# A change to a kernel

A Trainium2 kernel in raw Bass. Each change is traced through the code before it is run; then its result is given, and at the end why.

## The inputs

From the reference program:

~~~python
kernel_name = 'mk_perceiver_d1_seqx_r8_75bda9'
~~~

The reference program's inputs, by name, type and shape:

~~~text
x: float32 [16, 64, 128]
ctx_1024: float32 [16, 1601, 128]
L0_xattn_ln1_g: float32 [128]
L0_xattn_ln1_b: float32 [128]
L0_xattn_ln2_g: float32 [128]
L0_xattn_ln2_b: float32 [128]
L0_xattn_Wq: float32 [128, 1024]
L0_xattn_Wkv: float32 [128, 2048]
L0_xattn_Wo: float32 [1024, 128]
L0_attn_Wq: float32 [256, 128]
L0_attn_Wk: float32 [256, 128]
L0_attn_Wv: float32 [256, 128]
L0_attn_Wo: float32 [128, 256]
L0_attn_lq1: float32 [16, 8]
L0_attn_lk1: float32 [16, 8]
L0_attn_lq2: float32 [16, 8]
L0_attn_lk2: float32 [16, 8]
L0_attn_rms_scale: float32 [16]
L0_ffn_gate_w: float32 [8, 128]
L0_ffn_gate_b: float32 [8]
L0_ffn_expert_w: float32 [8, 128, 128]
L0_ffn_expert_b: float32 [8, 128]
~~~

## The kernel

This version passes the check below. Parts that the changes do not touch are left out, as marked.

~~~python
import concourse.bass as bass
from concourse import mybir
from contextlib import ExitStack
F32 = mybir.dt.float32
F16 = mybir.dt.float16
BF16 = mybir.dt.bfloat16
ALU = mybir.AluOpType
ACT = mybir.ActivationFunctionType
AX = mybir.AxisListType
B, NQ, D = 16, 64, 128
NCTX = 1601
H, DH = 16, 64
COLS = H * NQ
FULL = NCTX // 128
REST = NCTX - FULL * 128
TILES = FULL + 1
UNITS = TILES + 1
LAT = TILES
HALF = COLS // 2
GROUPS = 4
# ... lines 21 to 26 left out
SH, SD = 16, 8
NE = 8
class Turn:
    def __init__(self, off):
        self.off = off
    def plus(self, d):
        return Turn(self.off + d)
    def times(self, per, add=0):
        return per * self.off + add
class Signal:
    def __init__(self, sem, per=1):
        self.sem, self.per = sem, per
# ... lines 39 to 59 stand in the diff
    for u, (early, late) in enumerate(PLAN):
        order += early + ([("ol", 0), ("ol", 1)] if u == LATENTS_AT else []) + late
# ... lines 62 to 72 stand in the diff
              lq1, lk1, lq2, lk2, rms_scale, gate_w, gate_b, expert_w, expert_b, out):
    es = ExitStack()
    with es:
        def sb(name, shape, dt=F32):
            return es.enter_context(nc.sbuf_tensor(name, shape, dt))
        def sem(name, per=1):
            return Signal(es.enter_context(nc.semaphore(name)), per)
        ident = sb("ident", [128, 128])
        ident16 = sb("ident16", [128, 128], F16)
        ones = sb("ones", [128, 128])
        ones16 = sb("ones16", [1, 64], F16)
        rcol = sb("rcol", [128, 8])
# ... lines 85 to 97 left out
        q_hi = [part(2048 * p, 1024, F16) for p in range(2)]
        q_lo = [part(2048 * p + 1024, 1024, F16) for p in range(2)]
        p_hi = [part(4096 + 1024 * k, 512, F16) for k in range(NPB)]
        p_lo = [part(4608 + 1024 * k, 512, F16) for k in range(NPB)]
# ... lines 102 to 108 left out
        G_hi = sb("G_hi", [128, H, 256], F16)
        G_lo = sb("G_lo", [128, H, 256], F16)
        WO_hi = sb("WO_hi", [128, H, 256], F16)
        WO_lo = sb("WO_lo", [128, H, 256], F16)
# ... lines 113 to 115 left out
        lx = sb("lx", [NQ, B, D])
        lk_hi = sb("lk_hi", [NQ, B, D], F16)
        lk_lo = sb("lk_lo", [NQ, B, D], F16)
        lT = sb("lT", [128, B * NQ])
        lT_hi = sb("lT_hi", [128, B * NQ], F16)
        lT_lo = sb("lT_lo", [128, B * NQ], F16)
        cT_hi = [sb(f"cT_hi{p}", [128, NQ], F16) for p in range(2)]
        cT_lo = [sb(f"cT_lo{p}", [128, NQ], F16) for p in range(2)]
        ck_hi = [sb(f"ck_hi{p}", [NQ, D], F16) for p in range(2)]
        ck_lo = [sb(f"ck_lo{p}", [NQ, D], F16) for p in range(2)]
        raw = [sb(f"raw{p}", [128, TILES, D]) for p in range(2)]
        xk = [sb(f"xk{p}", [128, 2, TILES, D], F16) for p in range(2)]
        xk_hi, xk_lo = ([xk[p][:, k] for p in range(2)] for k in range(2))
        xT_hi = [sb(f"xT_hi{p}", [128, TILES * 128], F16) for p in range(2)]
        xT_lo = [sb(f"xT_lo{p}", [128, TILES * 128], F16) for p in range(2)]
        srow = sb("srow", [1, COLS])
        attnT = sb("attnT", [128, B * NQ])
        st = sb("st", [128, 16, 6])
        sm = sb("sm", [128, 8, 16])
        stc = sb("stc", [128, TILES, 6])
        smc = sb("smc", [128, 8, TILES])
        mhalf = sb("mhalf", [128, 16])
        mx = sb("mx", [128, 8, 4])
        m16 = sb("m16", [128, 8], F16)
        xres = raw[0][:, 0:TB, :]
        hn = raw[1][:, 0:TB, :]
        hT = xk[0][:].rearrange("p k t d -> p (k t d)")[:, 0:2 * B * NQ].bitcast(F32)
# ... lines 143 to 162 left out
        o_hi = lT[:].bitcast(F16).rearrange("p (c n) -> p c n", c=2)
        o_lo = ew[:].rearrange("p e o -> p (e o)").bitcast(F16).rearrange("p (c n) -> p c n", c=2)
        eb = sb("eb", [NE, 128])
        inv_dram = nc.dram_tensor("inv_dram", (2, COLS), F32, kind="Internal").ap()
        S = es.enter_context(nc.psum_tensor("S", [128, 4, 512], F32))
        OA = es.enter_context(nc.psum_tensor("OA", [128, 2, 512], F32))
        WW = es.enter_context(nc.psum_tensor("WW", [128, 2, 512], F32))
        W = [WW[:, k, :] for k in range(2)]
# ... lines 171 to 190 left out
        var_rdy = sem("var_rdy")
        rstd_rdy = sem("rstd_rdy")
        rstd_ctx = sem("rstd_ctx")
        lat_rdy = sem("lat_rdy")
        lat_t = sem("lat_t")
        lat_cp = sem("lat_cp")
        lat_hi = sem("lat_hi")
        lat_lo = sem("lat_lo")
        rstd_step = sem("rstd_step")
        s_done = sem("s_done", UNITS)
        e_done = sem("e_done", UNITS)
        lo_done = sem("lo_done", UNITS)
# ... lines 203 to 212 stand in the diff
        inv_row = sem("inv_row", 16)
        rb_in = sem("rb_in", 16)
        o_normed = sem("o_normed", 2)
        o_hi_done = sem("o_hi_done", 2)
        o_split = sem("o_split", 2)
        stats_ok = sem("stats_ok")
        normed = sem("normed")
        split_hi = sem("split_hi", GROUPS)
        split = sem("split", GROUPS)
        curT = sem("curT")
        curk = sem("curk")
        m16_done = sem("m16_done")
        srow_done = sem("srow_done")
        dve_step = sem("dve_step", 4)
# ... lines 227 to 230 left out
        def load_raw(sp, turn):
            p = turn.off % 2
            b = turn.times(1)
            first, last = ctx_in[b:b + 1, 0:FULL * 128, :], ctx_in[b:b + 1, FULL * 128:NCTX, :]
            sp.dma_start(raw[p][:, 0:FULL, :],
                         first.rearrange("o (p t) d -> p (o t) d", t=FULL)).then_inc(ld_raw[p].sem, 16)
            sp.dma_start(raw[p][0:REST, FULL, :],
                         last.rearrange("o p d -> p (o d)")).then_inc(ld_raw[p].sem, 16)
        FOLDS = 3 * H // 2
        fold_banks = [W[0][:, 0:256], W[1][:, 0:256], OA[:, 0, 0:256], OA[:, 1, 0:256]]
# ... lines 241 to 252 left out
            nc.vector.tensor_scalar(c(0), c(4), half, None, ALU.mult)
            link(nc.vector.tensor_tensor(c(5), c(2), c(2), ALU.mult))
            link(nc.vector.scalar_tensor_tensor(c(6), c(5), 32.0, c(3), ALU.mult, ALU.add))
            return nc.vector.tensor_scalar(c(7), c(6), 1.0 / D, EPS, ALU.mult, ALU.add)
        def bn(turn, t):
            r = rows_of(t)
            return nc.vector.bn_stats(stc[0:r, t, :], raw[turn.off % 2][0:r, t, :])
        def token_group(t, turn, g):
            if g < 3:
                return t[turn.off % 2][:, 4 * g:4 * g + 4, 1:D]
            return t[turn.off % 2][0:REST, FULL:TILES, 1:D]
        def raw_loaded(turn):
# ... lines 265 to 270 stand in the diff
            sp.wait_ge(den_inv.sem, den_inv.upto(turn))
            row = inv_dram[turn.off % 2]
            sp.dma_start(row.rearrange("(p j) -> p j", j=8), rinv[:]).then_inc(inv_row.sem, 16)
            sp.wait_ge(inv_row.sem, landed(turn))
            sp.dma_start(rb[:], row.rearrange("(o n) -> o n", o=1).to_broadcast([128, COLS])).then_inc(rb_in.sem, 16)
        def denominators(eng, vec, turn):
            eng.wait_ge(oa_free.sem, oa_free.upto(turn))
            eng.wait_ge(free["ol"].sem, free["ol"].upto(turn, 1))
            vec.tensor_tensor(srow[:], o_sb[0:1, 0, :], o_sb[0:1, 1, :], ALU.add).then_inc(srow_done.sem, 1)
        def normalise_outputs(eng, vec, turn):
            for k in range(2):
                cols = slice(k * HALF, (k + 1) * HALF)
                eng.wait_ge(rb_in.sem, landed(turn))
# ... lines 284 to 322 left out
        LAST = Turn(B - 1)
        LAST_OUT = {("pj", 0): OA[:, 0, :]}
        EARLY = TB - 1
        X1_AT, H_AT = 7, 12
        PJ_TILE, X1_TILE, H_TILE = 1, 2, 3
        def early_bank(k):
            return W[k][:, 0:128 * (4 if k == 0 else EARLY - 4)]
        def early_x1(pe):
            for k in range(2):
                for t in range(4 * k, min(4 * k + 4, EARLY)):
                    ins = nc.tensor.transpose(W[k][:, 128 * (t % 4):128 * (t % 4) + 128],
                                              attnT[:, 128 * t:128 * t + 128], ident[:])
            ins.then_inc(ta["x1t"].sem, 1)
        def early_variances(dve, link):
            wait(dve, "x1t", Turn(0))
            dve.wait_ge(ld_res.sem, 16)
            dve.wait_ge(split.sem, split.upto(LAST, GROUPS - 1))
# ... lines 340 to 344 left out
        def early_columns(pe):
            wait(pe, "h", Turn(0))
            for k in range(2):
                for t in range(4 * k, min(4 * k + 4, EARLY)):
                    ins = nc.tensor.transpose(W[k][:, 128 * (t % 4):128 * (t % 4) + 128], hn[:, t, :], ident[:])
            ins.then_inc(ta["ht"].sem, 1)
        def early_columns_out(act):
            wait(act, "ht", Turn(0))
            act.wait_ge(pv_done.sem, pv_done.upto(LAST.plus(-1), TILES - 1))
            for k in range(2):
                w = 128 * (4 if k == 0 else EARLY - 4)
                ins = nc.scalar.copy(hT[:, 512 * k:512 * k + w], early_bank(k))
            ins.then_inc(ta["hcopy"].sem, 1)
        def inverse_deviation(pool, n):
            pool.wait_ge(var_rdy.sem, n + 1)
            w = B if n < 2 else (EARLY if n == 2 else TB)
# ... lines 361 to 417 left out
        def small_weights_scalar(act, g):
# ... lines 419 to 423 left out
            if g == 0:
                ins = nc.scalar.copy(wqkT[:].rearrange("p k c n -> p (k c n)"), w)
            if g == 1:
                act.wait_ge(rms_rdy.sem, 1)
                nc.scalar.copy(wvaT[:], w[:, 0:256])
                ins = nc.scalar.activation(woaT[:].rearrange("p c n -> p (c n)"), w[:, 256:512], ACT.Copy,
                                           scale=rmsc[:])
            if g == 2:
                ins = nc.scalar.copy(gwT[:], w[:, 0:NE])
# ... lines 433 to 445 left out
        def side_out(item, turn):
            if turn is LAST and item in LAST_OUT:
                return LAST_OUT[item]
            return W[BANK[item]]
        def reciprocals(dve, turn):
            dve.wait_ge(den_col.sem, landed(turn))
# ... lines 452 to 454 left out
        def tail_vector(dve, link):
            def last_residual():
                wait(dve, "x1t", Turn(1))
                x_ = xres[:, EARLY, :]
                link(nc.vector.tensor_tensor(x_, OA[:, 1, 256:384], x_, ALU.add))
                variances(link, range(EARLY, TB))
            def keys(t, src):
# ... lines 462 to 464 left out
                k_ = src.rearrange("p (c n) -> p c n", c=2).unsqueeze(2).to_broadcast([128, 2, 4, 128])
                p_ = pick[:].unsqueeze(1).to_broadcast([128, 2, 4]).unsqueeze(3).to_broadcast([128, 2, 4, 128])
                nc.vector.tensor_tensor(Kx[t.off % 2][:], k_, p_, ALU.mult).then_inc(ta["kx"].sem, 1)
            def maxima(t, k):
                dve.wait_ge(ta["scores"].sem, ta["scores"].upto(t, k))
                src = S[:, 2 * k:2 * k + 2, :].rearrange("p g (k m) -> p (g k) m", m=64)
                nc.vector.tensor_reduce(amx[:, 16 * k:16 * k + 16], src, AX.X, ALU.max).then_inc(ta["max"].sem, 1)
# ... lines 472 to 474 left out
                nc.vector.tensor_tensor(E[t.off % 2][:, 2 * k:2 * k + 2].rearrange("p g c k (a m) -> p (g c k a) m", a=2),
                                        src, bc(amx[:, 16 * k:16 * k + 16], 64), ALU.subtract)\
# ... lines 477 to 518 left out
            for n in range(TB):
# ... lines 520 to 523 left out
                if n + 2 < TB:
                    keys(t.plus(2), W[0][:, 256:512])
# ... lines 526 to 542 left out
            link(nc.vector.tensor_tensor(L(0), W[0][:, 0:64].rearrange("p (t e) -> p t e", t=TB),
                                         gbias[:].unsqueeze(1).to_broadcast([128, TB, NE]), ALU.add))
            def largest(src, dst, tmp, mxi, m2i):
                link(nc.vector.tensor_reduce(g1[:, mxi, :], src, AX.X, ALU.max))
                link(nc.vector.tensor_tensor(tmp, src, bc(g1[:, mxi, :], NE), ALU.is_equal))
# ... lines 548 to 561 left out
            for t in range(TB):
# ... lines 563 to 567 left out
                nc.vector.tensor_tensor(xb[:, t, :], W[t % 2][:, 0:128], xres[:, t, :], ALU.add).then_inc(ex_b.sem, 1)
# ... lines 569 to 599 left out
        def tail_scalar(act, outputs_of_last, outputs_high, projected):
            def queries(t, src):
                wait(act, "projqk", t)
                nc.scalar.copy(Qs[t.off % 2][:].rearrange("p c n -> p (c n)"), src).then_inc(ta["q"].sem, 1)
            def values(t, src):
# ... lines 605 to 609 left out
                v = src.rearrange("p (j h d) -> p j h d", j=2, h=SH)
                for a in range(2):
                    r = slice(64 * a, 64 * a + 64)
                    ins = nc.scalar.copy(Vb[t.off % 2][r, :, :, a, 0:2 * SD], v[r])
# ... lines 614 to 618 left out
            def weights(t, r):
# ... lines 620 to 622 left out
                nc.scalar.copy(ET[t.off % 2][:, r].rearrange("p h n -> p (h n)"), OA[:, r % 2, :])\
                  .then_inc(ta["et_out"].sem, 1)
            def columns_out(t):
                wait(act, "oct_t", t)
                nc.scalar.copy(OcT[:].rearrange("p c n -> p (c n)"), OA[:, 0, 0:256]).then_inc(ta["oct"].sem, 1)
# ... lines 628 to 633 left out
            for n in range(TB):
                t = Turn(n)
                if n + 2 < TB:
                    queries(t.plus(2), W[0][:, 0:256])
                if n + 1 < TB:
                    values(t.plus(1), W[1])
# ... lines 640 to 654 left out
                if n == H_TILE:
                    wait(act, "ht", Turn(1))
                    nc.scalar.copy(hT[:, 128 * EARLY:128 * TB], OA[:, 0, 256:384]).then_inc(ta["hcopy"].sem, 1)
            columns_out(Turn(TB - 1))
            wait(act, "h2t", Turn(0))
            nc.scalar.copy(hT[:], S[:, 0:2, :].rearrange("p a n -> p (a n)")).then_inc(ta["h2copy"].sem, 1)
# ... lines 661 to 663 left out
            nc.scalar.copy(gT[:], OA[0:NE, :, :].rearrange("p a n -> p (a n)")).then_inc(ta["gt"].sem, 1)
        def tail_tensor(pe, side_item, weigh):
# ... lines 666 to 710 left out
            def weigh_values(t):
                wait(pe, "vb", t)
                for r in range(4):
                    pe.wait_ge(ta["et_out"].sem, ta["et_out"].upto(t, r))
                    for h in range(4):
                        c, n = h // 2, 2 * r + h % 2
                        for j in range(2):
                            ins = mm(W[c][64 * j:64 * j + 64, 2 * VW * n:2 * VW * n + 2 * VW],
# ... lines 719 to 732 left out
            pe.wait_ge(lo_done.sem, lo_done.upto(LAST, LAT - 1))
            project(Turn(0), S[:, 0, :])
            project_values(Turn(0), S[:, 1, :])
            weigh(LAST, TILES - 1)
            weigh(LAST, LAT)
            project(Turn(1), S[:, 2, :])
            self_scores(Turn(0))
            for n in range(TB):
# ... lines 741 to 743 left out
                if n == 0:
                    pe.wait_ge(oa_free.sem, oa_free.upto(LAST))
                    pe.wait_ge(free["ol"].sem, free["ol"].upto(LAST, 1))
                else:
                    wait(pe, "t12", t.plus(-1))
                if n + 2 < TB:
                    project(t.plus(2), W[0])
                if n + 1 < TB:
                    project_values(t.plus(1), W[1])
                if n > 1:
                    wait(pe, "x2", t.plus(-2))
                if n == PJ_TILE + 1:
                    pe.wait_ge(free["pj"].sem, free["pj"].upto(LAST))
# ... lines 757 to 780 left out
                if n == PJ_TILE:
                    side_item(("pj", 0), LAST)
# ... lines 783 to 791 left out
            for t in range(TB):
                ins = mm(W[0][:, NE * t:NE * t + NE], hT[:, 128 * t:128 * t + 128], gwT[:], start=True, stop=True)
# ... lines 794 to 800 left out
            def expert_bias(t):
                if t >= 2:
                    pe.wait_ge(ex_b.sem, t - 1)
                mm(W[t % 2][:, 0:128], gT[:, 128 * t:128 * t + 128], eb[:], start=True, stop=True)\
# ... lines 805 to 820 left out
        def _(sp):
            with nc.allow_non_contiguous_dma(reason="columns of gains and biases"):
                for k, v in enumerate((ln1_g, ln1_b, ln2_g, ln2_b)):
                    sp.dma_start(gb[:, k:k + 1], v.rearrange("(p o) -> p o", o=1)).then_inc(ld_gb.sem, 16)
                for k, v in enumerate((ln1_g, ln2_g)):
                    sp.dma_start(g0row[0:1, k, :], v[0:1].rearrange("(o n) -> o n", o=1)).then_inc(ld_gb.sem, 16)
            sp.dma_start(lx[:], x.rearrange("b q d -> q b d")).then_inc(ld_x.sem, 16)
            sp.dma_start(wq_sb[:], Wq).then_inc(ld_w.sem, 16)
            sp.dma_start(wkv_sb[:], Wkv).then_inc(ld_w.sem, 16)
            sp.dma_start(wo_sb[:], Wo.rearrange("(n p) d -> p n d", p=128)).then_inc(ld_w.sem, 16)
            load_raw(sp, Turn(0))
            load_raw(sp, Turn(1))
            for k, wt in enumerate((aWq, aWk)):
                sp.dma_start(wqk_sb[:, k], wt.rearrange("(c p) d -> p c d", p=128)).then_inc(ld_a.sem, 16)
            sp.dma_start(wv_sb[:], aWv.rearrange("(c p) d -> p c d", p=128)).then_inc(ld_a.sem, 16)
            sp.dma_start(woa_sb[:], aWo).then_inc(ld_a.sem, 16)
            for k, v in enumerate((lq1, lk1, lq2, lk2)):
                sp.dma_start(lv[:, k, :], v.rearrange("h (o d) -> o (h d)", o=1).to_broadcast([128, 128]))\
                  .then_inc(ld_a.sem, 16)
            with nc.allow_non_contiguous_dma(reason="one scale per row"):
                for h in range(8):
                    sp.dma_start(rmsc[16 * h:16 * h + 16, :], rms_scale.rearrange("(p o) -> p o", o=1))\
                      .then_inc(ld_a.sem, 16)
# ... lines 844 to 854 stand in the diff
                    sp.dma_start(xres[:], x.rearrange("(t j) q d -> (j q) t d", j=2)).then_inc(ld_res.sem, 16)
                if b > 0:
                    inverse_rows(sp, Turn(b - 1))
            inverse_rows(sp, LAST)
            sp.wait_ge(free["pj"].sem, free["pj"].upto(LAST))
            sp.dma_start(ew[:], expert_w.rearrange("e d o -> d e o")).then_inc(ld_ew.sem, 16)
            for t in range(TB):
                done = ex_odd if t % 2 else ex_add
                sp.wait_ge(done.sem, t // 2 + 1)
                sp.dma_start(out[2 * t:2 * t + 2].rearrange("j q d -> (j q) d"), xb[:, t, :]).then_inc(ex_out.sem, 16)
            sp.wait_ge(ex_out.sem, 16 * TB)
        @block.vector
        def _(dve):
            chain = [0]
            def link(ins):
                chain[0] += 1
                ins.then_inc(dve_link.sem, 1)
                dve.wait_ge(dve_link.sem, chain[0])
            def statistics(turn, u):
                if u == 0:
                    dve.wait_ge(ld_raw[turn.off % 2].sem, raw_loaded(turn))
                    if turn.off > 0:
# ... lines 877 to 889 stand in the diff
                if g == 0:
                    dve.wait_ge(normed.sem, normed.upto(turn))
                    if turn.off >= 2:
                        dve.wait_ge(pv_done.sem, pv_done.upto(turn.plus(-2), TILES - 1))
                nc.vector.tensor_copy(token_group(xk_hi, turn, g), token_group(raw, turn, g)).then_inc(split_hi.sem, 1)
            nc.vector.memset(st[:], 0.0)
            nc.vector.memset(stc[:], 0.0)
            nc.vector.memset(ones[:], 1.0)
            link(nc.vector.memset(ones16[:], 1.0))
            dve.wait_ge(consts.sem, 1)
            dve.wait_ge(ld_gb.sem, 96)
            dve.wait_ge(consts.sem, 2)
            for k in range(2):
                ins = nc.vector.tensor_scalar(fold[:, k, :], ident[:], gb[:, 2 * k:2 * k + 1], None, ALU.mult)
            link(ins)
            for k in range(2):
                ins = nc.vector.tensor_scalar(fold[0:1, k, :], ones[0:1, :], g0row[0:1, k, :], -1.0, ALU.mult, ALU.mult)
            link(ins)
            for k in range(2):
                ins = nc.vector.tensor_copy(fold[:, k, 0:1], gb[:, 2 * k + 1:2 * k + 2])
            ins.then_inc(folded.sem, 1)
            dve.wait_ge(ld_x.sem, 16)
            for rnd in range(2):
                for b in range(B):
                    ins = nc.vector.bn_stats(st[0:NQ, b, :], lx[:, b, :])
# ... lines 915 to 921 stand in the diff
                    nc.vector.tensor_reduce(amax[:, 0:1], wvT[:].rearrange("p n c -> p (n c)"), AX.X, ALU.max,
                                            apply_absolute_value=True)
                    nc.vector.tensor_reduce(amax[:, 1:2], wo_sb[:].rearrange("p n c -> p (n c)"), AX.X, ALU.max,
                                            apply_absolute_value=True).then_inc(amax_rdy.sem, 1)
                dve.wait_ge(rstd_rdy.sem, rnd + 1)
                for b in range(B):
                    ins = nc.vector.tensor_scalar(lx[:, b, :], lx[:, b, :], sm[0:NQ, 0, b:b + 1],
                                                  sm[0:NQ, 1, b:b + 1], ALU.subtract, ALU.mult)
                link(ins)
            nc.vector.memset(lx[:, :, 0:1], 1.0).then_inc(lat_rdy.sem, 1)
            dve.wait_ge(amax_all.sem, 1)
# ... lines 933 to 950 left out
            for g in range(GROUPS):
# ... lines 952 to 963 left out
            def queries_low(turn, c):
# ... lines 965 to 967 left out
                nc.vector.tensor_tensor(q_lo[p][:, cols], W[BANK[("q", c)]], q_hi[p][:, cols], ALU.subtract)\
                  .then_inc(free["q"].sem, 1)
            def maxima(turn, n):
                dve.wait_ge(pe_item["m"].sem, pe_item["m"].upto(turn, n))
                r, c = M_ORDER[n]
                if n == 0 and turn.off > 0:
                    dve.wait_ge(m16_done.sem, m16_done.upto(turn.plus(-1)))
                width = 512 if c < 3 else REST + NQ
                nc.vector.tensor_reduce(mx[:, r, c:c + 1], W[BANK[("m", n)]][:, 0:width], AX.X, ALU.max)\
                  .then_inc(free["m"].sem, 1)
                if n == MAXIMA - 1:
                    dve.wait_ge(free["m"].sem, free["m"].upto(turn, n))
                    if turn.off > 0:
                        dve.wait_ge(pe_item["mt"].sem, pe_item["mt"].upto(turn.plus(-1), 1))
                    nc.vector.tensor_reduce(m16[:], mx[:], AX.X, ALU.max, negate=True).then_inc(m16_done.sem, 1)
            def low_part(turn, u):
                r, k = rows_of(u), pbuf(turn, u)
                dve.wait_ge(e_done.sem, e_done.upto(turn, u))
                src = S[0:r, 2 * (u % 2):2 * (u % 2) + 2, :].rearrange("p a n -> p (a n)")
                nc.vector.tensor_tensor(p_lo[k][0:r, :], src, p_hi[k][0:r, :], ALU.subtract)\
                  .then_inc(lo_done.sem, 1)
            def slot(b, prep=True, post=True, stats=True):
                nxt = b.plus(1)
                for u in range(UNITS):
                    if stats:
                        statistics(b.plus(2), u)
                    for kind, k in PLAN[u][0] + PLAN[u][1]:
                        if kind == "q" and prep:
                            queries_low(nxt, k)
                        if kind == "m" and prep:
                            maxima(nxt, k)
                    if u == RECIPROCALS_AT and post:
                        reciprocals(dve, b.plus(-1))
                    if b is LAST and u == X1_AT + 1:
                        early_variances(dve, link)
                    if b is LAST and u == H_AT - 1:
                        normalise_tiles(dve, range(EARLY), 3).then_inc(ta["h"].sem, 1)
                    low_part(b, u)
                    if prep and u < 2:
                        split_high(nxt, 2 * u)
                        split_high(nxt, 2 * u + 1)
            for early, late in PLAN:
# ... lines 1010 to 1017 stand in the diff
                        maxima(Turn(0), k)
                        if k in WO_AFTER:
                            h = WO_AFTER[k]
                            dve.wait_ge(ev_w.sem, FOLDS + H + h + 1)
                            nc.vector.scalar_tensor_tensor(WO_lo[:, h, :], wo_banks[h % 4], wscale[:, 0:1],
                                                           WO_hi[:, h, :], ALU.mult, ALU.subtract)\
                              .then_inc(wo_lo_done.sem, 1)
            lambdas_vector(dve, link)
            slot(Turn(0), post=False)
            for b in range(1, B - 3):
                slot(Turn(b))
            slot(Turn(B - 3))
            slot(Turn(B - 2), stats=False)
            slot(LAST, prep=False, stats=False)
            tail_vector(dve, link)
        @block.gpsimd
        def _(pool):
# ... lines 1035 to 1040 stand in the diff
            nc.gpsimd.affine_select(out=ident[:], in_=ident[:], compare_op=ALU.not_equal, fill=1.0, base=0,
                                    pattern=[[-1, 128]], channel_multiplier=1).then_inc(consts.sem, 1)
            pool.wait_ge(consts.sem, 1)
            nc.gpsimd.tensor_copy(identb[:], ident[:])
            nc.gpsimd.tensor_copy(ident16[:], ident[:]).then_inc(consts.sem, 1)
            nc.gpsimd.affine_select(out=pick16[:], in_=pick16[:], compare_op=ALU.is_ge, fill=0.0, base=0,
                                    pattern=[[-SD, 16]], channel_multiplier=1).then_inc(pool_link.sem, 1)
            pool.wait_ge(pool_link.sem, 3)
            nc.gpsimd.affine_select(out=pick16[:], in_=pick16[:], compare_op=ALU.is_ge, fill=0.0, base=SD - 1,
                                    pattern=[[SD, 16]], channel_multiplier=-1)
            for j in range(2):
                pool.wait_ge(consts.sem, 2 + j)
# ... lines 1053 to 1056 left out
            for p in range(2):
                nc.gpsimd.memset(xk_hi[p][:, :, 0:1], 1.0)
                ins = nc.gpsimd.memset(xk_lo[p][:, :, 0:1], 0.0)
            ins.then_inc(pool_link.sem, 1)
            pool.wait_ge(pool_link.sem, 4)
            def inverse_deviation_ctx(turn):
                pool.wait_ge(stats_ok.sem, stats_ok.upto(turn))
                nc.gpsimd.tensor_tensor(smc[:, 1, :], smc[:, 7, :], mhalf[:, 0:TILES], ALU.pow)\
# ... lines 1065 to 1068 left out
            def split_tokens(turn):
                for g in range(GROUPS):
                    lo, hi, f = token_group(xk_lo, turn, g), token_group(xk_hi, turn, g), token_group(raw, turn, g)
                    pool.wait_ge(split_hi.sem, split_hi.upto(turn, g))
                    nc.gpsimd.tensor_tensor(lo, f, hi, ALU.subtract).then_inc(split.sem, 1)
# ... lines 1074 to 1077 left out
            def current_T(turn):
                p = turn.off % 2
                if turn.off >= 2:
                    pool.wait_ge(s_done.sem, s_done.upto(turn.plus(-2), LAT))
                nc.gpsimd.tensor_copy(cT_hi[p][:], at64(lT_hi, turn))
                nc.gpsimd.tensor_copy(cT_lo[p][:], at64(lT_lo, turn)).then_inc(curT.sem, 1)
            def current_k(turn):
                p = turn.off % 2
                if turn.off >= 2:
                    pool.wait_ge(pv_done.sem, pv_done.upto(turn.plus(-2), LAT))
                nc.gpsimd.tensor_copy(ck_hi[p][:], at_batch(lk_hi, turn))
                nc.gpsimd.tensor_copy(ck_lo[p][:], at_batch(lk_lo, turn)).then_inc(curk.sem, 1)
            def slot(b, prep=True, post=True, stats=True):
                if prep:
# ... lines 1092 to 1115 left out
            for b in range(1, B - 3):
                slot(Turn(b))
            slot(Turn(B - 3))
            slot(Turn(B - 2), stats=False)
            slot(LAST, prep=False, stats=False)
            tail_gpsimd(pool)
        @block.scalar
        def _(act):
            for n in range(FOLDS + H):
                act.wait_ge(pe_w.sem, n + 1)
                if n < FOLDS:
                    hp, kind = n // 3, n % 3
                    dst = (wqT[:, hp, :], wkT[:, hp, :], wvT[:, hp, :])[kind]
                    ins = nc.scalar.copy(dst, fold_bank(n)[:, 128:256] if kind == 0 else fold_bank(n))
# ... lines 1130 to 1132 left out
            def normalise(turn, tiles):
                if tiles[0] == 0:
                    act.wait_ge(rstd_ctx.sem, rstd_ctx.upto(turn))
                x_ = raw[turn.off % 2]
                for t in tiles:
                    r = rows_of(t)
                    ins = nc.scalar.activation(x_[0:r, t, :], x_[0:r, t, :], ACT.Identity, bias=smc[0:r, 2, t:t + 1],
                                               scale=smc[0:r, 1, t:t + 1])
                if tiles[-1] == TILES - 1:
                    ins.then_inc(normed.sem, 1)
            normalise(Turn(0), range(TILES))
            act.wait_ge(lat_cp.sem, 1)
            nc.scalar.copy(lT_hi[:], lT[:]).then_inc(lat_hi.sem, 1)
            act.wait_ge(sigma_rdy.sem, 1)
            for k in range(2):
                h = slice(8 * k, 8 * k + 8)
                nc.scalar.activation(G_hi[:, h].rearrange("p h c -> p (h c)"), G[:, h].rearrange("p h c -> p (h c)"),
                                     ACT.Copy, scale=sigma[:, 1:2]).then_inc(g_hi_rdy.sem, 1)
            def outputs_high(turn, k):
                act.wait_ge(o_normed.sem, o_normed.upto(turn, k))
                cols = slice(k * HALF, (k + 1) * HALF)
                nc.scalar.copy(o_hi[:, :, cols], o_sb[:, :, cols]).then_inc(o_hi_done.sem, 1)
            def queries_high(turn, c):
# ... lines 1156 to 1167 stand in the diff
                  .then_inc(free["mt"].sem, 1)
            def exponentials_high(turn, u):
                r, k = rows_of(u), pbuf(turn, u)
                act.wait_ge(s_done.sem, s_done.upto(turn, u))
                if not (turn.off == 0 and u < NPB):
                    act.wait_ge(pv_done.sem, pv_done.upto(turn, u - NPB))
                src = S[0:r, 2 * (u % 2):2 * (u % 2) + 2, :].rearrange("p a n -> p (a n)")
                nc.scalar.activation(p_hi[k][0:r, :], src, ACT.Exp, scale=sigma[0:r, 0:1])
            def exponentials_full(turn, u):
                r = rows_of(u)
                src = S[0:r, 2 * (u % 2):2 * (u % 2) + 2, :].rearrange("p a n -> p (a n)")
                nc.scalar.activation(src, src, ACT.Exp, scale=sigma[0:r, 0:1]).then_inc(e_done.sem, 1)
            def outputs(turn):
                act.wait_ge(pv_done.sem, pv_done.upto(turn, TILES - 1))
                nc.scalar.copy(o_sb[:, 0, :], OA[:].rearrange("p a n -> p (a n)")).then_inc(oa_free.sem, 1)
            def latent_outputs(turn):
                act.wait_ge(pv_done.sem, pv_done.upto(turn, LAT))
                for k in range(2):
                    nc.scalar.copy(o_sb[:, 1, k * HALF:(k + 1) * HALF], W[BANK[("ol", k)]])\
                      .then_inc(free["ol"].sem, 1)
            def projected(turn):
                act.wait_ge(pe_item["pj"].sem, pe_item["pj"].upto(turn))
                dst = attnT[:, 64 * turn.off:64 * turn.off + 64]
                nc.scalar.activation(dst, side_out(("pj", 0), turn)[:, 0:NQ], ACT.Copy, scale=wscale[:, 1:2])\
                  .then_inc(free["pj"].sem, 1)
            def side_item(item, nxt, old, prep, post):
# ... lines 1194 to 1201 stand in the diff
                    projected(old)
            def slot(b, prep=True, post=True, stats=True):
                nxt, old = b.plus(1), b.plus(-1)
                for u in range(UNITS):
                    early, late = PLAN[u]
                    exponentials_high(b, u)
                    for item in early:
                        side_item(item, nxt, old, prep, post)
                    exponentials_full(b, u)
                    if u == 0 and post:
                        outputs(old)
                    if u == LATENTS_AT and post:
                        latent_outputs(old)
                    if u in OUTPUTS_HIGH_AT and post:
                        outputs_high(old, OUTPUTS_HIGH_AT[u])
                    for item in late:
                        side_item(item, nxt, old, prep, post)
                    if b is LAST and u == H_AT:
                        early_columns_out(act)
                    if stats and u in NORMALISE_AT:
                        normalise(b.plus(2), NORMALISE_AT[u])
            for early, late in PLAN:
                for item in early + late:
# ... lines 1225 to 1234 left out
                    if item == ("m", MAXIMA // 2):
                        normalise(Turn(1), range(TILES))
            slot(Turn(0), post=False)
            for b in range(1, B - 3):
                slot(Turn(b))
            slot(Turn(B - 3))
            slot(Turn(B - 2), stats=False)
            slot(LAST, prep=False, stats=False)
# ... lines 1243 to 1247 left out
        def _(pe):
# ... lines 1249 to 1251 left out
            for n in range(FOLDS):
                hp, kind = n // 3, n % 3
                if n >= 4:
                    pe.wait_ge(ev_w.sem, n - 3)
                w = (wq_sb[:, 128 * hp:128 * hp + 128], wkv_sb[:, 128 * hp:128 * hp + 128],
                     wkv_sb[:, H * DH + 128 * hp:H * DH + 128 * hp + 128])[kind]
# ... lines 1258 to 1265 left out
            for b in range(B):
# ... lines 1267 to 1280 left out
            def bank_free(item, turn):
                if turn is LAST and item in LAST_OUT:
                    return
                bank = BANK[item]
                if bank in last_user:
                    (kind, k), t = last_user[bank]
                    pe.wait_ge(free[kind].sem, free[kind].upto(t, k))
                last_user[bank] = (item, turn)
            def side_item(item, turn):
                kind, k = item
                w, p = side_out(item, turn), turn.off % 2
                bank_free(item, turn)
                if kind == "q":
                    if k == 0:
                        pe.wait_ge(curT.sem, curT.upto(turn))
                    for j in range(8):
                        h, c, dst = 8 * (k % 2) + j, 128 * (k // 2), w[:, 64 * j:64 * j + 64]
# ... lines 1298 to 1317 stand in the diff
                    else:
                        mm(w[:, 0:REST], rows, xT_hi[p][:, 1536:1536 + REST], start=True, stop=True)
                        ins = mm(w[:, REST:REST + NQ], q_hi[p][:, COLS + 128 * r:COLS + 128 * r + 128], cT_hi[p][:],
                                 start=True, stop=True)
                if kind == "mt":
                    pe.wait_ge(m16_done.sem, m16_done.upto(turn))
                    for j in range(4):
                        ins = mm(w[0:1, 128 * j:128 * j + 128], m16[:, 4 * k + j:4 * k + j + 1], ident16[:],
                                 start=True, stop=True)
                if kind == "pj":
                    pe.wait_ge(o_split.sem, o_split.upto(turn, 1))
                    for n in range(2 * H):
                        h, c = n // 2, n % 2
                        whi, wlo = (t_[:, h, 128 * c:128 * c + 128] for t_ in (WO_hi, WO_lo))
                        ohi, olo = (t_[:, c, 64 * h:64 * h + 64] for t_ in (o_hi, o_lo))
                        mm(w[:, 0:NQ], whi, ohi, start=n == 0, stop=False)
                        mm(w[:, 0:NQ], whi, olo, start=False, stop=False)
                        ins = mm(w[:, 0:NQ], wlo, ohi, start=False, stop=n == 2 * H - 1)
                ins.then_inc(pe_item[kind].sem, 1)
            def scores(turn, u):
                p, r = turn.off % 2, rows_of(u)
                if not (turn.off == 0 and u < 2):
                    pe.wait_ge(lo_done.sem, lo_done.upto(turn, u - 2))
# ... lines 1341 to 1346 stand in the diff
                    hi, lo, qc = cT_hi[p][:], cT_lo[p][:], COLS
                cols = [slice(qc + HALF * k, qc + HALF * k + HALF) for k in range(2)]
                for k in range(2):
                    mm(score_bank(u, k)[0:r], hi, q_hi[p][:, cols[k]], start=True, stop=False)
                for k in range(2):
                    mm(score_bank(u, k)[0:r], hi, q_lo[p][:, cols[k]], start=False, stop=False)
                if u == LAT:
                    for k in range(2):
                        mm(score_bank(u, k)[0:r], ones16[:], q_hi[p][0:1, HALF * k:HALF * k + HALF],
                           start=False, stop=False)
                for k in range(2):
                    ins = mm(score_bank(u, k)[0:r], lo, q_hi[p][:, cols[k]], start=False, stop=True)
                ins.then_inc(s_done.sem, 1)
            def weigh(turn, u):
                p, r, kb = turn.off % 2, rows_of(u), pbuf(turn, u)
# ... lines 1362 to 1364 left out
                if u < LAT:
                    hi, lo, first, last = xk_hi[p][0:r, u, :], xk_lo[p][0:r, u, :], u == 0, u == TILES - 1
                    dst = [OA[:, k, :] for k in range(2)]
                else:
                    pe.wait_ge(curk.sem, curk.upto(turn))
                    hi, lo, first, last = ck_hi[p][:], ck_lo[p][:], True, True
                    for k in range(2):
                        bank_free(("ol", k), turn)
                    dst = [W[BANK[("ol", k)]] for k in range(2)]
                ph, pl = p_hi[kb], p_lo[kb]
                cols = [slice(HALF * k, HALF * k + HALF) for k in range(2)]
                for k in range(2):
                    mm(dst[k], hi, ph[0:r, cols[k]], start=first, stop=False)
                for k in range(2):
                    mm(dst[k], hi, pl[0:r, cols[k]], start=False, stop=False)
                for k in range(2):
                    ins = mm(dst[k], lo, ph[0:r, cols[k]], start=False, stop=last)
                ins.then_inc(pv_done.sem, 1)
            def slot(b, prep=True, post=True):
                nxt, old = b.plus(1), b.plus(-1)
                def side_items(items):
                    for item in items:
                        if item[0] in PREP and prep:
                            side_item(item, nxt)
                        if item[0] not in PREP and post:
                            side_item(item, old)
                for u in range(UNITS):
                    scores(b, u)
                    side_items(PLAN[u][0])
                    if u >= 2:
                        weigh(b, u - 2)
                    elif post and u == 0:
                        weigh(old, TILES - 1)
                    elif post and u == LATENTS_AT:
                        weigh(old, LAT)
                    side_items(PLAN[u][1])
                    if b is LAST and u == X1_AT:
                        pe.wait_ge(free["pj"].sem, free["pj"].upto(Turn(2 * EARLY - 1)))
# ... lines 1403 to 1406 left out
            for early, late in PLAN:
                for item in early + late:
                    if item[0] in PREP:
# ... lines 1410 to 1417 left out
            for b in range(1, B - 3):
                slot(Turn(b))
            slot(Turn(B - 3))
            slot(Turn(B - 2))
            slot(LAST, prep=False)
# ... lines 1423 to 1427 left out
def kernel(**inputs):
# ... lines 1429 to 1433 left out
    for name in _INS:
        a = np.ascontiguousarray(inputs[name])
        arrays[name] = a
        args.append(nc.dram_tensor(name, a.shape, mybir.dt.from_np(a.dtype), kind="ExternalInput").ap())
    args.append(nc.dram_tensor("out", (B, NQ, D), F32, kind="ExternalOutput").ap())
    perceiver(nc, *args)
    return run_bass_kernel_spmd(nc, [arrays], core_ids=[0]).results[0]["out"]
~~~

## The check

Each version is built for the chip and then run in the instruction-level simulator with its race detector on. The run must end, and the outputs must be finite and agree with the reference within bounds. A version can fail by a data race, a semaphore race, a deadlock, NaN or inf, wrong values, a read of memory that it has not written, or a refusal by the build. The simulator fills memory that was never written with NaN and refuses most reads of bytes that still belong to an earlier tile. The race detector takes semaphore waits and drains, with what follows from them, as order. Queue order serves between TensorE's matmuls and transposes, except in the row-tile case below; on another engine it does not order a compute instruction's write after an earlier compute instruction's read, whatever the distance. It also counts as data races, when nothing orders them, two engines on one PSUM bank and 32-partition quadrant, reads included; two matmuls from different row tiles of one tiling mode into one bank and quadrant; and two Pool instructions in which different Q7 cores both read or both write the same 16 partitions, the cores being counted from each operand's start partition. A wait on an engine's compute instruction covers its earlier compute instructions. Most reads of SBUF or PSUM bytes last written under another tensor's name are refused, padding included.

## Change 1, to the kernel above

~~~diff
--- before.py
+++ after.py
@@ -39,21 +39,29 @@
     def upto(self, turn, k=0):
         return turn.times(self.per, k + 1)
 MAXIMA = 32
-M_ORDER = [(r, 0) for r in range(8)]
+LONG = [(r, c) for c in range(3) for r in range(8)]
+SHORT = [(r, 3) for r in range(8)]
+M_ORDER = LONG[0:6]
 for _k in range(8):
-    M_ORDER += [(2 * _k % 8, 1 + _k // 4), ((2 * _k + 1) % 8, 1 + _k // 4), (_k, 3)]
-assert sorted(M_ORDER) == [(r, c) for r in range(8) for c in range(4)]
+    M_ORDER += LONG[2 * _k + 6:2 * _k + 8] + SHORT[_k:_k + 1]
+M_ORDER += LONG[22:24]
+assert sorted(M_ORDER) == sorted(LONG + SHORT)
 def some(first, count):
     return [("m", n) for n in range(first, first + count)]
 PLAN = [([], []),
         ([], []),
-        ([("q", 0)], [("q", 1)]),
-        ([("t", 0)], some(0, 1)),
-        ([("t", 1)] + some(1, 1), some(2, 2)),
-        ([("t", 2)] + some(4, 1), [("q", 2)] + some(5, 1)),
-        ([("t", 3)] + some(6, 1), [("q", 3)] + some(7, 1))]
-PLAN += [(some(4 * u - 20, 2), some(4 * u - 18, 2)) for u in range(7, 13)]
-PLAN += [([("mt", 0), ("mt", 1)], [("pj", 0)])]
+        ([], []),
+        ([("q", 0), ("q", 1)], some(0, 1)),
+        (some(1, 2), some(3, 2)),
+        ([("q", 2), ("q", 3)], some(5, 1)),
+        (some(6, 2), some(8, 2)),
+        (some(10, 2), some(12, 2)),
+        (some(14, 2), some(16, 1)),
+        (some(17, 2), some(19, 2)),
+        (some(21, 2), some(23, 1)),
+        (some(24, 2), some(26, 2)),
+        (some(28, 2), some(30, 2)),
+        ([("mt", 0), ("mt", 1)], [("pj", 0)])]
 LATENTS_AT = 1
 def bank_of_items():
     order = []
@@ -62,11 +70,12 @@
     return {item: n % 2 for n, item in enumerate(order)}
 BANK = bank_of_items()
 assert BANK[("ol", 0)] != BANK[("ol", 1)]
-STATS_AT = {0: range(0, 3), 1: range(3, 6), 2: range(6, 10), 3: range(10, 13)}
-NORMALISE_AT = {7: range(0, 3), 8: range(3, 6), 11: range(6, 9), 12: range(9, 13)}
-RECIPROCALS_AT = 5
-OUTPUTS_HIGH_AT = {9: 0, 10: 1}
-PREP = ("q", "t", "m", "mt")
+STATS_AT = {0: range(0, 4), 1: range(4, 7), 2: range(7, 11), 3: range(11, 13)}
+COMBINE_AT = 5
+NORMALISE_AT = {6: [0], 7: [1, 2], 8: [3, 4, 5], 9: [6], 10: [7], 11: [8, 9], 12: [10, 11], 13: [12]}
+RECIPROCALS_AT = 6
+OUTPUTS_HIGH_AT = {10: 0, 11: 1}
+PREP = ("q", "m", "mt")
 def rows_of(u):
     return 128 if u < FULL else (REST if u == FULL else NQ)
 def perceiver(nc, x, ctx_in, ln1_g, ln1_b, ln2_g, ln2_b, Wq, Wkv, Wo, aWq, aWk, aWv, aWo,
@@ -203,10 +212,13 @@
         pv_done = sem("pv_done", UNITS)
         oa_free = sem("oa_free")
         pe_item = {k: sem("pe_" + k, n) for k, n in
-                   (("q", 4), ("t", 4), ("m", MAXIMA), ("mt", 2), ("pj", 1))}
+                   (("q", 4), ("m", MAXIMA), ("mt", 2), ("pj", 1))}
         q_hi_done = sem("q_hi_done", 4)
-        free = {"q": sem("q_lo_done", 4), "t": sem("t_copied", 4), "m": sem("m_reduced", MAXIMA),
+        free = {"q": sem("q_lo_done", 4), "m": sem("m_reduced", MAXIMA),
                 "mt": sem("m_row", 2), "ol": sem("ol_copied", 2), "pj": sem("pj_copied", 1)}
+        xt_first = sem("xt_first", 16)
+        xt_second = sem("xt_second", 16)
+        xt_low = sem("xt_low", 16)
         den_col = sem("den_col", 16)
         den_scaled = sem("den_scaled")
         den_inv = sem("den_inv")
@@ -265,6 +277,18 @@
             return 32 * (turn.off // 2) + 32
         def landed(turn):
             return turn.times(16, 16)
+        def transposes(sp, turn):
+            p = turn.off % 2
+            def columns(t, lo, hi):
+                return t[p][:, 128 * lo:128 * hi].rearrange("q (t k) -> q t k", k=128)
+            if turn.off >= 2:
+                sp.wait_ge(s_done.sem, s_done.upto(turn.plus(-2), LAT))
+            sp.wait_ge(split_hi.sem, split_hi.upto(turn, 1))
+            sp.dma_start(columns(xT_hi, 0, 8), xk_hi[p][:, 0:8], transpose=True).then_inc(xt_first.sem, 16)
+            sp.wait_ge(split_hi.sem, split_hi.upto(turn, GROUPS - 1))
+            sp.dma_start(columns(xT_hi, 8, TILES), xk_hi[p][:, 8:TILES], transpose=True).then_inc(xt_second.sem, 16)
+            sp.wait_ge(split.sem, split.upto(turn, GROUPS - 1))
+            sp.dma_start(columns(xT_lo, 0, TILES), xk_lo[p][:], transpose=True).then_inc(xt_low.sem, 16)
         def inverse_rows(sp, turn):
             sp.wait_ge(srow_done.sem, srow_done.upto(turn))
             sp.dma_start(rcol[:], srow[:].rearrange("o (p j) -> o p j", j=8)).then_inc(den_col.sem, 16)
@@ -844,11 +868,11 @@
             sp.dma_start(gw_sb[:], gate_w).then_inc(ld_a.sem, 16)
             sp.dma_start(gbias[:], gate_b.rearrange("(o e) -> o e", o=1).to_broadcast([128, NE])).then_inc(ld_a.sem, 16)
             sp.dma_start(eb[:], expert_b).then_inc(ld_a.sem, 16)
-            sp.wait_ge(split.sem, split.upto(Turn(0), GROUPS - 1))
+            transposes(sp, Turn(0))
             load_raw(sp, Turn(2))
             for b in range(B):
-                if b + 3 <= B:
-                    sp.wait_ge(split.sem, split.upto(Turn(b + 1), GROUPS - 1))
+                if b + 1 < B:
+                    transposes(sp, Turn(b + 1))
                 if b + 3 < B:
                     load_raw(sp, Turn(b + 3))
                 if b + 3 == B:
@@ -877,13 +901,15 @@
                         dve.wait_ge(normed.sem, normed.upto(turn.plus(-1)))
                 for t in STATS_AT.get(u, ()):
                     ins = bn(turn, t)
-                if u == 3:
-                    k = [0]
+                    if t == TILES - 1:
+                        ins.then_inc(dve_step.sem, 1)
+                if u == COMBINE_AT:
+                    dve.wait_ge(dve_step.sem, dve_step.upto(turn))
+                    k = [1]
                     def step(ins):
                         ins.then_inc(dve_step.sem, 1)
                         dve.wait_ge(dve_step.sem, dve_step.upto(turn, k[0]))
                         k[0] += 1
-                    step(ins)
                     last = stats_combine(128, TILES, step, half=-0.5, st=stc, sm=smc)
                     last.then_inc(stats_ok.sem, 1)
             def split_high(turn, g):
@@ -915,7 +941,7 @@
                 link(ins)
                 stats_combine(NQ, B, link).then_inc(var_rdy.sem, 1)
                 if rnd == 0:
-                    for u in range(4):
+                    for u in range(COMBINE_AT + 1):
                         statistics(Turn(0), u)
                 if rnd == 1:
                     dve.wait_ge(ev_w.sem, FOLDS)
@@ -1010,8 +1036,8 @@
                 for kind, k in early + late:
                     if kind == "q":
                         queries_low(Turn(0), k)
-                    if (kind, k) == ("t", 0):
-                        for u in range(4):
+                    if (kind, k) == ("q", 3):
+                        for u in range(COMBINE_AT + 1):
                             statistics(Turn(1), u)
                         small_weights_vector(dve, link)
                     if kind == "m":
@@ -1035,6 +1061,8 @@
             nc.gpsimd.memset(sm[:].rearrange("p a b -> p (a b)"), 1.0)
             nc.gpsimd.memset(mhalf[:], -0.5)
             nc.gpsimd.memset(pick16[:], 1.0)
+            for p in range(2):
+                nc.gpsimd.memset(xk[p][:, :, FULL, :], 0.0)
             nc.gpsimd.memset(mask[:], 0.0).then_inc(pool_link.sem, 1)
             nc.gpsimd.memset(ident[:], 0.0).then_inc(pool_link.sem, 1)
             pool.wait_ge(pool_link.sem, 2)
@@ -1156,12 +1184,6 @@
                 act.wait_ge(pe_item["q"].sem, pe_item["q"].upto(turn, c))
                 p = turn.off % 2
                 nc.scalar.copy(q_hi[p][:, c * HALF:(c + 1) * HALF], W[BANK[("q", c)]]).then_inc(q_hi_done.sem, 1)
-            def transposed(turn, g):
-                act.wait_ge(pe_item["t"].sem, pe_item["t"].upto(turn, g))
-                p, w = turn.off % 2, (512 if g < 3 else REST)
-                src = W[BANK[("t", g)]].bitcast(F16)
-                nc.scalar.copy(xT_hi[p][:, 512 * g:512 * g + w], src[:, 0:w])
-                nc.scalar.copy(xT_lo[p][:, 512 * g:512 * g + w], src[:, 512:512 + w]).then_inc(free["t"].sem, 1)
             def shift_row(turn, k):
                 act.wait_ge(pe_item["mt"].sem, pe_item["mt"].upto(turn, k))
                 nc.scalar.copy(q_hi[turn.off % 2][0:1, k * HALF:(k + 1) * HALF], W[BANK[("mt", k)]][0:1, :])\
@@ -1194,8 +1216,6 @@
                 kind, k = item
                 if kind == "q" and prep:
                     queries_high(nxt, k)
-                if kind == "t" and prep:
-                    transposed(nxt, k)
                 if kind == "mt" and prep:
                     shift_row(nxt, k)
                 if kind == "pj" and post:
@@ -1298,20 +1318,14 @@
                         mm(dst, G_hi[:, h, c:c + 128], cT_hi[p][:], start=True, stop=False)
                         mm(dst, G_hi[:, h, c:c + 128], cT_lo[p][:], start=False, stop=False)
                         ins = mm(dst, G_lo[:, h, c:c + 128], cT_hi[p][:], start=False, stop=True)
-                if kind == "t":
-                    pe.wait_ge(split.sem, split.upto(turn, k))
-                    w16 = w.bitcast(F16)
-                    for t in (range(4 * k, 4 * k + 4) if k < 3 else [FULL]):
-                        r = rows_of(t)
-                        for x_, o in ((xk_hi, 0), (xk_lo, 512)):
-                            c = o + 128 * (t - 4 * k)
-                            ins = nc.tensor.transpose(w16[:, c:c + r], x_[p][0:r, t, :], ident16[0:r, 0:r])
                 if kind == "m":
                     r, c = M_ORDER[k]
                     if r % 4 == 0 and c in (0, 3):
                         pe.wait_ge(q_hi_done.sem, q_hi_done.upto(turn, r // 4 + (2 if c == 3 else 0)))
-                    if r == 0:
-                        pe.wait_ge(free["t"].sem, free["t"].upto(turn, c))
+                    if (r, c) == (0, 0):
+                        pe.wait_ge(xt_first.sem, landed(turn))
+                    if (r, c) in ((0, 2), (0, 3)):
+                        pe.wait_ge(xt_second.sem, landed(turn))
                     rows = q_hi[p][:, 128 * r:128 * r + 128]
                     if c < 3:
                         ins = mm(w, rows, xT_hi[p][:, 512 * c:512 * c + 512], start=True, stop=True)
@@ -1341,6 +1355,7 @@
                 if u == 0:
                     pe.wait_ge(free["mt"].sem, free["mt"].upto(turn, 1))
                     pe.wait_ge(free["q"].sem, free["q"].upto(turn, 3))
+                    pe.wait_ge(xt_low.sem, landed(turn))
                 if u < LAT:
                     hi, lo, qc = xT_hi[p][:, 128 * u:128 * u + r], xT_lo[p][:, 128 * u:128 * u + r], 0
                 else:
~~~

### Trace

**Step 1. The hunks.**
- M_ORDER: now c-major long columns with the shorts threaded in. PLAN: no "t" items, 14 entries.
- STATS_AT, COMBINE_AT=5, NORMALISE_AT, RECIPROCALS_AT=6, OUTPUTS_HIGH_AT and PREP are shifted.
- Semaphores: `pe_t` and `t_copied` go; `xt_first`, `xt_second`, `xt_low` come.
- `transposes(sp, turn)`: three transposing DMAs, xk_hi/xk_lo to xT_hi/xT_lo.
- SP: `transposes` replaces the bare `split` waits.
- DVE statistics: the last bn increments `dve_step`; the combine moves to u=5.
- DVE prologue: statistics run through range(6); Turn(1) statistics and `small_weights_vector` move from ("t",0) to ("q",3).
- Pool: tile FULL of both xk is zeroed.
- ACT and PE: "t" code goes; PE waits on the xt semaphores.

**Step 2. Tables.** M_ORDER has 6 + 8·3 + 2 = 32 entries. (0,0) is n=0, (4,0) n=4, (0,3) n=8, (4,3) n=20. PLAN counts 3 empty entries, ten working ones (u=3..12) and one more, 14 = UNITS. The m runs are 0 | 1,2,3,4 | 5 | 6–9 | 10–13 | 14–16 | 17–20 | 21–23 | 24–27 | 28–31, all 32 once and in order. The asserts hold.

**Step 3. q_hi before the m items.** Does any m read columns not yet written? n=0 waits q0 and n=4 waits q1. n=8, (0,3), waits `upto(turn, 2)`, and q2, q3 stand at u=5, before m8 at u=6. n=20 waits q3. All four waits are reachable and cover the reads.

**Step 4. xT before the m items.** `xt_first` fills tiles 0–7, columns 0–1023, so c=0 and c=1. c=2 (1024–1535) and c=3 (from 1536) need `xt_second`; its first user is (0,3), n=8, which waits. Later ones follow on PE. xT_lo is read only by `scores`, whose u=0 waits `xt_low`. The low reads therefore come after the landing.

**Step 5. Transpose operands.** Source `[128, 8, 128]` and destination `[128, 8, 128]` are fp16 in SBUF, issued from SP. The Trainium skill's DMA page wants HWDGE, an SBUF destination, 2-byte data, partitions a multiple of 16 and 32-byte alignment. Steps of 128 elements are 256 bytes; 1024 elements are 2048 bytes. For three dims the natural reading is first and last exchanged, out[d,t,p] = in[p,t,d], which is what `xT[:, 128*t + p]` needs; the Trainium skill does not say it for three dims. Both shapes fit. All transposes are on one queue, so the two-stream corruption the same page warns of does not arise.

**Step 6. Never-written bytes.** Tile 12 has REST = 65 rows, yet the DMA reads 128. Are rows 65–127 written? `memset(xk[p][:, :, FULL, :], 0.0)` writes both halves for both p, then column 0 is set to 1.0 or 0.0 behind `pool_link >= 2`, where the mask and ident memsets come after the new ones and so cover them. Is SP ordered behind these? split_hi(0) follows `normed`, which follows rstd_ctx, which Pool produces after waiting `pool_link >= 4`. The chain reaches the DMA. No added increment disturbs pool_link's counts.

**Step 7. Overwrites.** xT for turn t waits `s_done(t-2, LAT)`; the m items and scores of t-2 all precede it on PE. xk of t-2: `split_high` waits `pv_done(t-2, TILES-1)`, and PE had by then waited all three xt semaphores, so the DMA reads are over. Pool's xk_lo write follows split_hi. hT over xk[0] waits pv_done of turn 14, with the same cover.

**Step 8. Semaphore counts with two turns.** Could xt_first(t+1) be in flight while xt_first(t) is awaited? split_hi(t+1,·) comes in DVE slot t after `low_part(b, 0)`, hence after e_done(t,0), scores(t,0) and the PE waits on all three for turn t. So each semaphore has one outstanding DMA, and `landed` = 16t+16 is exact.

**Step 9. Removed waits.** PE's "t" waited `split`, which also guarded `weigh` reading xk. Now scores u=0 waits xt_low, whose DMA SP issued only after `split(turn, 3)`. The guard survives. ACT's `free["t"]` goes with its users. load_raw(b+3) still follows split(b+1) inside `transposes`; at b=13 the xres load follows split(14). The added b=14 wait is on split(15), done in slot 14.

**Step 10. dve_step.** t=12 falls at u=3 and increments once; u=5 waits 4·off+1; k begins at 1 and three chained steps reach 4·off+4. Part of `stats_combine` is left out, but the old code used one step for bn and the rest there, so the total of four is unchanged. smc and stc rewrites wait `normed(turn-1)`, which trails the readers.

**Step 11. Cycles.** In slot b, SP needs s_done(b-1), DVE's u=0,1 and Pool's split; then inverse_rows feeds reciprocals at u=6. PE's m0 at u=3 needs only u=0. Banks: ol0, ol1, q0, q1, m0..m4 take 0,1,0,1,0,1,0,1,0; q2 takes 1, q3 0, m5 1. Within a slot, each item waits the one two before it, drained by DVE at the same or an earlier u and before low_part(u). `scores(u+1)` needs lo_done(u-1) only. NORMALISE_AT covers 0..12 once, `normed` at u=13, and rstd is asked at u=6, after the combine. pj is item 40, bank 0, as before; `bank_free` guards its meeting with ol0.

**Step 12. Prologue.** Turn(1) statistics at ("q",3) need raw[1] and normed(0), both available; ACT asks rstd_ctx(1) at m16, after q3. `small_weights_vector` now follows m0–m4. If ACT waited `rms_rdy` before q2, a cycle would be possible; the trigger lines of the small weights on ACT and PE are left out, so this stays undecided.

**Step 13. Weighing.** No printed line shows a fault. The riskiest new access is the transposing DMA's read of tile 12's padding, closed by the FULL memset and the rstd_ctx chain. The residual risks are the unseen small-weight triggers (a deadlock) and the three-dim transpose. The forecast is a pass.

Verdict before the run: it passes the check (chance of passing: 75 in 100).

### Result

The version passed the check. It also gave the right result on a Trainium2 chip.

## Why change 1 passed

A near version failed with a data race:

~~~text
RaceCondition: Serialization hazard (Pool instruction with Q7 core 4 writing SBUF partitions 64-79 then Pool instruction with Q7 core 0 writing SBUF partitions 64-79): the earlier instruction is Pool instruction #7 and engine Pool is only synchronized with Pool instructions through #4 when the current instruction issues; two Q7 cores both reading, or both writing, the same 16 SBUF partitions at the same time can corrupt data and hang the Pool engine (seen on trn2 hardware). Make the Pool engine wait for the earlier instruction's completion before it issues the current one.
Earlier instruction:
[cut]
~~~

From that version to this one:

~~~diff
--- before.py
+++ after.py
@@ -1063,5 +1063,5 @@
             nc.gpsimd.memset(pick16[:], 1.0)
             for p in range(2):
-                nc.gpsimd.memset(xk[p][64:128, :, FULL, :], 0.0)
+                nc.gpsimd.memset(xk[p][:, :, FULL, :], 0.0)
             nc.gpsimd.memset(mask[:], 0.0).then_inc(pool_link.sem, 1)
             nc.gpsimd.memset(ident[:], 0.0).then_inc(pool_link.sem, 1)
~~~

The riskiest added access is `transpose=True` on `xk_hi[p][:, 8:TILES]` and `xk_lo[p][:]`. These read 128 rows of tile `FULL`, while the token splits write only `0:REST` (65) rows. The padding is written by `nc.gpsimd.memset(xk[p][:, :, FULL, :], 0.0)`.

How that memset is sliced decides the case. The rule comes from the message: Pool must wait before two of its instructions write the same 16 partitions with different Q7 cores, whatever the bytes. Cores count from the operand's start partition, and the GPSIMD page of the Trainium skill says consecutive Pool instructions do not synchronise the cores.

With `[:, :, FULL, :]` the start is 0, so core 4 writes partitions 64-79, as in the neighbouring full-height memsets. With `[64:128, ...]` the start is 64, and core 0 writes 64-79. The message reports exactly that: core 4, then core 0, on 64-79, with Pool synchronised only through #4. The earlier instruction #7 is likely one of the 128-partition memsets in front, such as `mhalf` or `pick16`; the message does not name it. No wait stands between them.

The full height also rewrites rows 0-63, which is harmless: the token writes come later.

The trace in hindsight. The forecast was right, but the trace never counted Q7 cores. Step 6 decided it: `memset(xk[p][:, :, FULL, :], 0.0)` fills the padding before SP reads it. It checked bytes and `pool_link`, not which core writes partitions 64-79.

Step 11 is false in "drained by DVE": `free["ol"]`, `free["mt"]` and `free["pj"]` are raised by `nc.scalar.copy` or `nc.scalar.activation` on ACT; DVE drains only q and m. The other counts hold on recounting, among them 32 maxima, 14 PLAN entries and pj at index 40.

Step 10 rested on left-out lines of `stats_combine`, and step 12 on the small-weight triggers. The pass settles both, and the correct chip result settles step 5's three-dim transpose order for these shapes.

To carry over. When a change adds a Pool memset or copy, count the Q7 cores from its start partition and compare with unwaited Pool neighbours on the same 16 partitions, even where the tensors differ.
